# A change to a kernel

A Trainium2 kernel in raw Bass. Each change is traced through the code before it is run; then its result is given, and at the end why.

## The inputs

The reference program's inputs, by name, type and shape:

~~~text
x: float32 [16, 256, 256]
ctx_768: float32 [16, 120, 192]
L0_attn_in_proj_w: float32 [4, 768, 256]
L0_attn_in_proj_b: float32 [4, 768]
L0_attn_out_proj_w: float32 [4, 256, 256]
L0_attn_out_proj_b: float32 [4, 256]
L0_attn_ffn1_w: float32 [4, 1024, 256]
L0_attn_ffn1_b: float32 [4, 1024]
L0_attn_ffn2_w: float32 [4, 256, 1024]
L0_attn_ffn2_b: float32 [4, 256]
L0_attn_ln1_w: float32 [4, 256]
L0_attn_ln1_b: float32 [4, 256]
L0_attn_ln2_w: float32 [4, 256]
L0_attn_ln2_b: float32 [4, 256]
L0_attn_final_w: float32 [256]
L0_attn_final_b: float32 [256]
L0_xattn_Wq: float32 [256, 256]
L0_xattn_bq: float32 [256]
L0_xattn_Wk: float32 [192, 256]
L0_xattn_bk: float32 [256]
L0_xattn_Wv: float32 [192, 256]
L0_xattn_bv: float32 [256]
L0_xattn_W1: float32 [256, 512]
L0_xattn_b1: float32 [512]
L0_xattn_W2: float32 [512, 256]
L0_xattn_b2: float32 [256]
L0_ffn_W1: float32 [8, 256, 1024]
L0_ffn_b1: float32 [8, 1024]
L0_ffn_W2: float32 [8, 1024, 256]
L0_ffn_b2: float32 [8, 256]
L0_ffn_Wr: float32 [256, 8]
L0_ffn_br: float32 [8]
~~~

## The kernel

This version passes the check below. Parts that the changes do not touch are left out, as marked.

~~~python
from contextlib import ExitStack
import concourse.bass as bass
from concourse import mybir
ALU = mybir.AluOpType
ACT = mybir.ActivationFunctionType
AX = mybir.AxisListType
F32 = mybir.dt.float32
F16 = mybir.dt.float16
BF16 = mybir.dt.bfloat16
P = 128
D = 256
KD = D // P
B, T = 16, 256
N_TOK = B * T
GT = 512
NG = N_TOK // GT
TT = GT // P
GB = GT // T
L = 4
H, HD = 16, 16
F = 1024
KF = F // P
C = 4
S, E_CTX = 120, 192
# ... lines 25 to 29 left out
R_MAX = 63
class Signal:
    def __init__(self, sem, per, unit=1):
        self.sem, self.per, self.unit = sem, per, unit
    def credit(self):
        return self.per * self.unit
    def after(self, n, k=None):
        k = self.per if k is None else k
        return n * (self.per * self.unit) + (self.per + k) * self.unit
# ... lines 39 to 41 left out
    def __init__(self, sem, per, unit=1, spent=None):
        self.sem, self.start = (spent.sem, spent.after(L * NG - 1)) if spent else (sem, 0)
# ... lines 44 to 50 left out
    last = None
# ... lines 52 to 58 left out
class NormBuffers:
    def __init__(self, sb, name, gate):
# ... lines 61 to 64 left out
        self.half = sb(f"{name}_half", [P, TT], mybir.dt.int32)
# ... lines 66 to 72 left out
def norm_root(dve, buf, steps, value):
# ... lines 74 to 81 left out
    dve.tensor_scalar(buf.half[:, :], buf.var[:, :].bitcast(mybir.dt.int32), 1, None,
                      ALU.logical_shift_right).then_inc(steps, 1)
    dve.wait_ge(steps, value(k + 2))
    dve.tensor_scalar(buf.root[0][:, :].bitcast(mybir.dt.int32), buf.half[:, :], -1.0, float(0x5F3759DF),
# ... lines 86 to 108 left out
def send_high(sp, high, QS, KS, m, queries, keys, done):
    for dst, tile, width, firsts in ((QS, 2 * m, queries, (0, 2)), (KS, 2 * m + 1, keys, (0, 1))):
        for first in firsts:
            sp.dma_start(dst[first:P:4, 4 * m:4 * m + 4, 0:width], high[:, tile, 0:width]).then_inc(done.sem, 16)
def send_low(sp, low, QS, KS, m, queries, keys, done):
    for dst, tile, width, first in ((QS, 2 * m, queries, 1), (KS, 2 * m + 1, keys, 2)):
        sp.dma_start(dst[first:P:4, 4 * m:4 * m + 4, 0:width], low[:, tile, 0:width]).then_inc(done.sem, 16)
def send_maximum(sp, mrow, QS, c, done):
    sp.dma_start(QS[R_MAX:P:P // 2, 2 * c:2 * c + 2, :], mrow[c % 2][:, :]).then_inc(done.sem, 16)
class CrossStart:
# ... lines 119 to 121 left out
    def __init__(self, sb, sem, shared, dram):
        self.shared, self.dram, self.x, self.z = shared, dram, shared["x"], shared["z"]
        self.w_half = shared["w_half"]
        assert KF2 * D == KD * F2
        at, self.views = 0, {}
# ... lines 127 to 140 left out
        self.half = sb("c_half_bits", [P, n], mybir.dt.int32)
        self.root = [sb(f"c_root{i}", [P, n], F32) for i in range(2)]
        def sig(name, per, unit=1):
            return Signal(sem("c_" + name), per, unit)
        self.s_const, self.s_w_in, self.s_w_hi, self.s_w_lo, self.s_qb, self.s_zeros = (
# ... lines 146 to 149 left out
        self.zf, self.mix, self.z1 = sig("zf", TT), sig("mix", 3), sig("z1", TT)
    def load_constants(self, sp):
        sp.dma_start(self.rows[:, :], self.dram["cross_rows"].partition_broadcast(P)).then_inc(self.s_const, 16)
        sp.dma_start(self.cols[:, :], self.dram["cross_cols"]).then_inc(self.s_const, 16)
        sp.dma_start(self.ctx32[:, :, :], self.dram["ctx"][:, :, 0:GB * S]).then_inc(self.ctx_in.sem, 16)
    def load_x0(self, sp, n):
        sp.dma_start(self.x0, self.dram["x"][n * GT:(n + 1) * GT].rearrange("(t p) d -> p t d", p=P))\
          .then_inc(self.x0_in.sem, 16)
    def load_weights(self, sp, i):
        if i > 0:
            sp.wait_ge(self.s_w_in, 16 * i)
        sp.dma_start(self.w_raw[i], self.dram["cross_weights"][:, slice(*self.SPLITS[i])]).then_inc(self.s_w_in, 16)
    def load_key_rows(self, sp):
        sp.wait_ge(self.s_const, 16 * 2)
        sp.dma_start(self.shared["KS"][3:P:4, :, :], self.dram["cross_key_rows"]).then_inc(self.s_const, 16)
# ... lines 165 to 173 left out
    def query_bias(self, dve):
        dve.wait_ge(self.s_const, 16 * 2)
        dve.tensor_scalar(self.qbias[:, :], self.cols[:, 0:4:2], HD ** -0.5, None, ALU.mult).then_inc(self.s_qb, 1)
# ... lines 177 to 181 left out
    def joint_root(self, dve, n):
        stats, mean_var, var, square, slope, half, root, rooted = (
            self.stats, self.mean_var, self.var, self.square, self.slope, self.half, self.root, self.rooted)
# ... lines 185 to 194 left out
        dve.tensor_scalar(half[:, :], var[:, :].bitcast(mybir.dt.int32), 1, None, ALU.logical_shift_right)\
           .then_inc(rooted.sem, 1)
        dve.wait_ge(rooted.sem, rooted.after(n, k + 2))
        dve.tensor_scalar(root[0][:, :].bitcast(mybir.dt.int32), half[:, :], -1.0, float(0x5F3759DF),
# ... lines 199 to 222 left out
    def sum_stats(self, dve, n):
        dve.wait_ge(self.mix.sem, self.mix.after(n))
# ... lines 225 to 231 left out
    def add_first(self, pool, n, i):
# ... lines 233 to 236 left out
        pool.wait_ge(self.mix.sem, self.mix.after(n, i))
        second, op = ((self.row["fw"], ALU.mult), (self.row["fb"], ALU.add), (None, ALU.add))[i]
        second = self.x0 if second is None else second.unsqueeze(1).to_broadcast([P, TT, D])
        pool.tensor_tensor(self.z[0][:, :, :], self.z[0][:, :, :], second, op).then_inc(self.mix.sem, 1)
def decoder(nc, sb, sem, psum, shared, dram):
    x, ident, ident16, QS, KS, VS = (shared[k] for k in ("x", "ident", "ident16", "QS", "KS", "VS"))
    W, M, SC, O = psum["W"], psum["M"], psum["S"], psum["O"]
    start = shared["start"]
    END_OF = L * NG - 1
    CH = 512
# ... lines 247 to 252 left out
    at = 0
# ... lines 254 to 256 left out
        at += k * cols
    NH32 = 4
    rows = shared["spare"][:, NH32 * GT:NH32 * GT + 2 * D].rearrange("p (i n) -> p i n", i=2)
    value_cols, value_cols_in = shared["value_cols"], shared["value_cols_in"]
    cols = sb("cols", [P, 20], F32)
    AHEAD_COLS = 8
    qbias = sb("qbias", [P, 2], F32)
# ... lines 264 to 270 stand in the diff
    QK = shared["QK"]
    qk32 = shared["qk32"]
    mx, mrow, PR, OTs, On, oT = (shared[k] for k in ("mx", "mrow", "PR", "OTs", "On", "oT"))
    rden = shared["rden"]
    h32 = shared["spare"][:, 0:NH32 * GT].rearrange("p (m n) -> p m n", m=NH32)
    hT = [sb(f"hT_{h}", [P, KF, GT], F16) for h in range(2)]
    def sig(name, per, unit=1):
        return Signal(sem("d_" + name), per, unit)
    s_const, s_rows, s_x_first, s_x = sem("d_const"), sem("d_rows_in"), sem("d_x_first"), sem("d_x_in")
    s_init, s_masks = sem("d_init"), sem("d_masks")
    raw_in, w_hi, w_lo = [sig(f"raw_in{i}", NCH // NRAW, 16) for i in range(NRAW)], sig("w_hi", NCH), sig("w_lo", NCH)
    ahead_in, qb_ready, row_in, back_in = sig("ahead_in", 1, 16), sig("qb_ready", 1), \
        [sig(f"row_in{i}", 1, 16) for i in range(2)], sig("back_in", 1, 16)
    ln1_steps, z1 = sig("ln1_steps", NORM_STEPS), sig("z1", TT)
    T1_ps, xh1, xf1, xl1 = sig("T1_ps", KD), sig("xh1", KD), sig("xf1", KD), sig("xl1", KD)
    V_ps, v_f = sig("V_ps", 2), sig("v_f", 2)
    QK_ps, qk_h, qk_f, qk_l = sig("QK_ps", 4), sig("qk_h", 4), sig("qk_f", 4), sig("qk_l", 4)
    heads_in = [sig(f"heads_in{m}", 6, 16) for m in range(2)]
    ST = 3
# ... lines 290 to 295 stand in the diff
    xb1, xb2 = sig("xb1", 1), sig("xb2", 1)
    ln2_steps, z2 = sig("ln2_steps", NORM_STEPS), sig("z2", TT)
    T2_ps, xh2, xf2, xl2 = sig("T2_ps", KD), sig("xh2", KD), sig("xf2", KD), sig("xl2", KD)
    H_ps, h_f, h_h = sig("H_ps", KF), sig("h_f", KF), sig("h_h", KF)
    h_l = [sig(f"h_l{i}", KF // 2) for i in range(2)]
    Y_ps, y_x = sig("Y_ps", TT), sig("y_x", TT)
    shared["spent"] = {"H_ps": H_ps, "h_f": h_f, "h_h": h_h, "h_l": h_l[0], "Y_ps": Y_ps, "y_x": y_x, "xo": xo,
# ... lines 303 to 313 left out
    def tiles_of(ahead, front, back, tail):
        a, f, b, t = ((lambda *x, on=on: [(stage, k) for stage, *ks in x for k in ks] if on else [])
                      for on in (ahead, front, back, tail))
# ... lines 317 to 364 left out
        at = n // NG * KD + k
        return value_cols[:, at:at + 1]
    def group(g, off):
        return (g + off) % NG if isinstance(g, int) else g + off
    block_ctx = ExitStack()
    block = block_ctx.enter_context(nc.Block())
    @block.sync
    def _(sp):
        for s in (*raw_in, ahead_in, *row_in, back_in, *heads_in, *m_in, start.x0_in, start.ctx_in):
            sp.sem_inc(s.sem, s.credit())
# ... lines 375 to 381 stand in the diff
            part_from_wait(sp, shared["sp_gate"])
            sp.wait_ge(qk_h.sem, qk_h.after(n, 2 * m + 2))
            send_high(sp, QK[0], QS, KS, m, GT, GT, heads_in[m])
        def heads_low(n, m):
            sp.wait_ge(S_ps.sem, S_ps.after(n - 1, 2 * ST * (m + 1)))
            part_from_wait(sp, shared["sp_gate"])
            sp.wait_ge(qk_l.sem, qk_l.after(n, 2 * m + 2))
            send_low(sp, QK[1], QS, KS, m, GT, GT, heads_in[m])
        def maximum(n, c):
            sp.wait_ge(mrow_in.sem, mrow_in.after(n, c + 1))
            send_maximum(sp, mrow, QS, c, m_in[c % 2])
        def raw(l, chunks):
            for i in chunks:
# ... lines 395 to 399 left out
                sp.dma_start(w_raw[i % NRAW][:, :], dram["weights"][bass.ds(l, 1), :, i * CH:(i + 1) * CH]
                             .rearrange("a p n -> (a p) n")).then_inc(raw_in[i % NRAW].sem, 16)
        def columns(l, part, done):
            sp.dma_start(cols[:, part], dram["cols"][bass.ds(l, 1), :, part].rearrange("a p c -> (a p) c"))\
# ... lines 404 to 411 left out
        def row(l, i):
            last = (xb1, xb2)[i]
            sp.wait_ge(last.sem, last.after(l * NG - 1))
            part_from_wait(sp, shared["sp_gate"])
            sp.dma_start(rows[:, i, :], dram["rows"][bass.ds(l, 1), i, :].rearrange("a n -> (a n)")
# ... lines 417 to 422 left out
        def body(kind, n, g, swap, l, ahead, front, back, tail):
# ... lines 424 to 431 left out
            if kind is PRE:
                sp.dma_start(QS[3:P:4, :, :], dram["query_rows"]).then_inc(s_rows, 16)
                sp.dma_start(KS[3:P:4, :, :], dram["key_rows"]).then_inc(s_rows, 16)
                sp.dma_start(x[:, TT:, :], xd[:, TT:]).then_inc(s_x, 16)
            if front:
                maximum(n, 2)
            if ahead:
# ... lines 439 to 444 left out
            if front:
                maximum(n, 3)
            if ahead:
# ... lines 448 to 450 left out
            if ahead:
# ... lines 452 to 460 left out
            if kind is TAIL:
# ... lines 462 to 464 left out
                sp.wait_ge(xb1.sem, xb1.after(END_OF))
                sp.wait_ge(xb2.sem, xb2.after(END_OF))
                start.load_weights(sp, 1)
            if kind is END:
                sp.wait_ge(start.mix.sem, start.mix.after(0))
                start.load_x0(sp, 1)
                for s in h_l:
# ... lines 472 to 475 left out
    def _(pe):
        for s in (T1_ps, V_ps, QK_ps, M_ps, MT_ps, S_ps, O_ps, OS_ps, OT_ps, OP_ps, T2_ps, H_ps, Y_ps):
            pe.sem_inc(s.sem, s.credit())
        pe.wait_ge(s_const, 16 * 2)
# ... lines 480 to 502 left out
        def diagonals(bank_pair, r, s, first, half):
            blocks = bank_pair[:, r * GT:(r + 1) * GT]
            if s < 2:
                at = first + half * HALF
                return blocks.rearrange("p (i k) -> p i k", i=2)[:, :, at:at + HALF]
            return blocks.rearrange("p (x k) -> p x k", x=4)[:, :, half * HALF:(half + 1) * HALF]
        def unit_columns(r, s):
            times = 2 if s < 2 else 4
            return ident_b[64 * r:64 * r + HALF, :].unsqueeze(1).to_broadcast([HALF, times, HALF])
        def row_scores(n, c, s):
            if c % 2 == 0 and s == 0:
                pe.wait_ge(heads_in[c // 2].sem, heads_in[c // 2].after(n))
            pe.wait_ge(mx_in.sem, mx_in.after(n, ST * c + s))
            for i, b in ((0, s), (1, s)) if s < 2 else ((0, 0), (0, 1), (1, 0), (1, 1)):
                q, keys, at = (b * T + P, T, i * T) if s < 2 else (b * T, P, i * T + b * P)
                for r in range(2):
                    pe.matmul(M[:, r * GT + at:r * GT + at + keys], QS[64 * r:64 * r + R_MAX, 2 * c + i, q:q + P],
                              KS[64 * r:64 * r + R_MAX, 2 * c + i, b * T:b * T + keys], start=at == 0, stop=False)
            for half in range(2):
                for r in range(2):
                    last = pe.matmul(diagonals(M, r, s, P, half), mask_q[64 * r:64 * r + HALF, half, :],
                                     unit_columns(r, s), start=False, stop=half == 1)
            last.then_inc(M_ps.sem, 1)
        def key_scores(n, c, s):
            if s == 0:
                pe.wait_ge(m_in[c % 2].sem, m_in[c % 2].after(n, c // 2 + 1))
            pe.wait_ge(p_in.sem, p_in.after(n, ST * c + s))
# ... lines 530 to 541 stand in the diff
            pe.wait_ge(mx_in.sem, mx_in.after(n, ST * (c + 1)))
            pe.matmul(bank[0:C * TT, 0:P], mx[c % 2].rearrange("p h t -> p (h t)"), ident16[:, :], start=True, stop=True)\
              .then_inc(MT_ps.sem, 1)
# ... lines 545 to 551 stand in the diff
                for u in range(C):
                    at = (u % 2) * GT + (u // 2) * T
                    pe.matmul(O[32 * u:32 * u + 32, b * T:(b + 1) * T], VS[:, 2 * b, C * c + u, :],
                              probs[:, b, at:at + T], start=True, stop=False)
                for u in range(C):
                    at = (u % 2) * GT + (u // 2) * T + b * P
                    last = pe.matmul(O[32 * u:32 * u + 32, b * T + P:(b + 1) * T], VS[:, 2 * b + 1, C * c + u, :],
                                     probs[:, 2, at:at + P], start=False, stop=True)
            last.then_inc(O_ps.sem, 1)
        def turn_outputs(kind, n, t):
# ... lines 562 to 564 left out
            for c in range(C):
# ... lines 566 to 581 left out
        def shrunk(kind, n, t):
            bank = free_tile(pe, kind, n, "Y", t)
            if t == 0:
                pe.wait_ge(h_h.sem, h_h.after(n - 2))
                for s in h_l:
# ... lines 587 to 589 left out
        def body(kind, n, g, swap, l, ahead, front, back, tail):
            if kind is PRE:
                pe.wait_ge(s_rows, 16 * 2)
                pe.wait_ge(s_masks, 1)
            if kind is HEAD:
                pe.wait_ge(s_init, 1)
            if front:
# ... lines 597 to 602 left out
            if front:
# ... lines 604 to 607 left out
            if front:
# ... lines 609 to 613 left out
            if ahead:
                pe.wait_ge(z1.sem, z1.after(n + 1))
                turn(kind, n, "T1", 0, T1_ps, z[0])
            if front:
# ... lines 618 to 623 left out
            if front:
                row_scores(n, 3, 0)
                key_scores(n, 1, 0)
            if ahead:
# ... lines 628 to 632 left out
            if front:
# ... lines 634 to 639 left out
            if ahead:
# ... lines 641 to 644 left out
            if front:
                key_scores(n, 1, 2)
                row_scores(n, 3, 2)
            if ahead:
# ... lines 649 to 651 left out
            if front:
# ... lines 653 to 661 left out
            if ahead:
                row_scores(n + 1, 0, 0)
            if front:
# ... lines 665 to 667 left out
            if ahead:
                queries_keys(kind, n, 3)
            if front:
                key_scores(n, 3, 0)
            if ahead:
# ... lines 673 to 675 left out
            if front:
                key_scores(n, 3, 1)
            if ahead:
                row_scores(n + 1, 0, 2)
            if front:
                attend(n, 2)
                key_scores(n, 3, 2)
            if ahead:
# ... lines 684 to 689 left out
            if ahead:
# ... lines 691 to 694 left out
            if ahead:
# ... lines 696 to 702 left out
            if ahead:
                turn_maxima(kind, n, n + 1, 1)
            if front:
# ... lines 706 to 710 left out
    def _(act):
        for s in (w_hi, xf1, xh1, v_f, qk_f, qk_h, mrow_in, p_in, o_in, oh, xf2, xh2, h_f, h_h):
# ... lines 713 to 736 left out
        def query_key(kind, n, m, out, done):
# ... lines 738 to 740 left out
            act.activation(out, tile(kind, "QK", m)[:, :], ACT.Identity, bias=bias,
                           scale=(HD ** -0.5 if query else 1.0) / WS).then_inc(done.sem, 1)
        def query_key_high(kind, n, m):
            if m == 0:
                act.wait_ge(heads_in[0].sem, heads_in[0].after(n - 1))
                act.wait_ge(heads_in[1].sem, heads_in[1].after(n - 1))
                act.wait_ge(qk_l.sem, qk_l.after(n - 1))
            query_key(kind, n, m, QK[0][:, m, :], qk_h)
        def query_key_full(kind, n, m):
            act.wait_ge(qk_l.sem, qk_l.after(n, m - 1))
            query_key(kind, n, m, qk32[:, m % 2, :], qk_f)
        def values(kind, n, k):
# ... lines 753 to 755 left out
            act.activation(VS[:, 2 * k:2 * k + 2, :, 0:HD],
# ... lines 757 to 779 left out
        def max_row(kind, n, c):
            act.wait_ge(MT_ps.sem, MT_ps.after(n, c + 1))
            act.wait_ge(m_in[c % 2].sem, m_in[c % 2].after(n, c // 2))
            act.activation(mrow[c % 2][:, :], tile(kind, "MT", c)[0:C * TT, 0:P], ACT.Copy).then_inc(mrow_in.sem, 1)
# ... lines 784 to 789 left out
        def gelu(kind, n, m):
            act.wait_ge(H_ps.sem, H_ps.after(n - 1, m + 1))
            if m >= NH32:
                act.wait_ge(h_l[0].sem, h_l[0].after(n - 1, m - NH32 + 1))
            else:
                act.wait_ge(h_l[1].sem, h_l[1].after(n - 2, m + 1))
            act.activation(h32[:, m % NH32, :], tile(kind, "H", m)[:, :], ACT.Gelu,
                           bias=cols[:, COL["f1b"] + m:COL["f1b"] + m + 1], scale=1.0 / WS).then_inc(h_f.sem, 1)
        def exps(n, c, s):
            if s == 0:
                act.wait_ge(O_ps.sem, O_ps.after(n, c - 1))
            act.wait_ge(S_ps.sem, S_ps.after(n, ST * c + s + 1))
            act.activation(PR[c % 2][:, s, :], SC[:, :], ACT.Exp).then_inc(p_in.sem, 1)
# ... lines 803 to 807 left out
        def body(kind, n, g, swap, l, ahead, front, back, tail):
            if kind is HEAD:
                act.wait_ge(s_init, 1)
            if front:
# ... lines 812 to 821 left out
            if ahead:
# ... lines 823 to 825 left out
            if front:
# ... lines 827 to 829 left out
            if ahead:
                norm1_high(kind, n + 1, 0)
            if front:
                exps(n, 1, 0)
            if ahead:
                norm1(kind, n + 1, 1)
                norm1_high(kind, n + 1, 1)
            if front:
# ... lines 838 to 840 left out
            if ahead:
# ... lines 842 to 848 left out
            if front:
                exps(n, 1, 2)
            if ahead:
# ... lines 852 to 854 left out
            if front:
# ... lines 856 to 863 left out
            if front:
# ... lines 865 to 868 left out
            if front:
                exps(n, 3, 0)
            if ahead:
# ... lines 872 to 874 left out
            if ahead:
                query_key_high(kind, n + 1, 3)
            if front:
# ... lines 878 to 891 left out
            if ahead:
# ... lines 893 to 901 left out
            if ahead:
# ... lines 903 to 905 left out
            if front:
# ... lines 907 to 917 left out
    def _(dve):
        for s in (w_lo, qb_ready, ln1_steps, z1, xl1, mx_in, rd_in, on_in, ol, xo, ln2_steps, z2, xl2, y_x, h_l[1],
# ... lines 920 to 928 left out
        def hidden_low(n, m):
# ... lines 930 to 933 left out
            dve.tensor_tensor(hT[1][:, m, :], h32[:, m % NH32, :], hT[0][:, m, :], ALU.subtract)\
               .then_inc(h_l[1].sem, 1)
        def query_bias(l):
            dve.wait_ge(ahead_in.sem, ahead_in.after(l))
            dve.tensor_scalar(qbias[:, :], cols[:, 0:4:2], HD ** -0.5, None, ALU.mult).then_inc(qb_ready.sem, 1)
# ... lines 939 to 947 left out
        def outputs(kind, n, t):
# ... lines 949 to 952 left out
            dve.reciprocal(rden[:, t, :], bank[:, :, HD]).then_inc(rd_in.sem, 1)
            dve.wait_ge(rd_in.sem, rd_in.after(n - 1, t + 1))
            dve.tensor_tensor(On[:, t, :].rearrange("p (h d) -> p h d", h=H), bank[:, :, 0:HD],
                              rden[:, t, :].unsqueeze(2).to_broadcast([P, H, HD]), ALU.mult)\
               .then_inc(on_in.sem, 1)
        def attended(kind, n, g, k):
            if k == 0:
                dve.wait_ge(xb1.sem, xb1.after(n - 1))
# ... lines 961 to 963 left out
        def shrunk(kind, n, g, t):
            if t == 0:
                dve.wait_ge(xb2.sem, xb2.after(n - 2))
# ... lines 967 to 985 left out
        def maxima(n, c, s):
            dve.wait_ge(M_ps.sem, M_ps.after(n, ST * c + s + 1))
            if s == 0:
                dve.wait_ge(MT_ps.sem, MT_ps.after(n, c - 1))
            if s < 2:
                out, src = mx[c % 2][:, :, 2 * s + 1], M[:, :].rearrange("p (h k) -> p h k", h=C)
            else:
                out = mx[c % 2][:, :, 0:TT:2]
                src = M[:, :].rearrange("p (h b k) -> p h b k", h=C, b=GB)
            dve.tensor_reduce(out, src, AX.X, ALU.max, negate=True).then_inc(mx_in.sem, 1)
        def body(kind, n, g, swap, l, ahead, front, back, tail):
            if kind is PRE:
                dve.wait_ge(s_x_first, 16)
                norm1(0, 0)
                dve.memset(VS[:, :, :, :], 1.0).then_inc(s_init, 1)
                dve.wait_ge(s_const, 16 * 2)
# ... lines 1002 to 1009 stand in the diff
                maxima(n, 2, 0)
            if back:
                outputs(kind, n, 0)
                outputs(kind, n, 1)
                outputs(kind, n, 2)
                outputs(kind, n, 3)
            if swap == 1:
                weights(l, "qkv")
            if front:
# ... lines 1019 to 1021 left out
            if front:
# ... lines 1023 to 1025 left out
            if ahead:
# ... lines 1027 to 1031 left out
            if front:
                maxima(n, 3, 0)
            if ahead:
# ... lines 1035 to 1038 left out
            if front:
# ... lines 1040 to 1042 left out
            if front:
# ... lines 1044 to 1055 left out
            if ahead:
# ... lines 1057 to 1059 left out
            if ahead:
# ... lines 1061 to 1063 left out
            if ahead:
# ... lines 1065 to 1069 left out
            if ahead:
# ... lines 1071 to 1093 left out
            if kind is TAIL:
                start.first_scaled(dve, 1)
                start.query_bias(dve)
                start.weights_low(dve, 0)
            if kind is END:
                start.weights_low(dve, 1)
        all_bodies(dve, body)
# ... lines 1101 to 1108 stand in the diff
            if m == 0:
                pool.wait_ge(heads_in[0].sem, heads_in[0].after(n - 1))
                pool.wait_ge(heads_in[1].sem, heads_in[1].after(n - 1))
            pool.tensor_tensor(QK[1][:, m, :], qk32[:, m % 2, :], QK[0][:, m, :], ALU.subtract).then_inc(qk_l.sem, 1)
        def hidden_low(n, m):
            pool.wait_ge(h_h.sem, h_h.after(n - 1, m + 1))
            pool.wait_ge(h_f.sem, h_f.after(n - 1, m + 1))
            if m == 0:
                pool.wait_ge(Y_ps.sem, Y_ps.after(n - 2))
            pool.tensor_tensor(hT[1][:, m, :], h32[:, m % NH32, :], hT[0][:, m, :], ALU.subtract).then_inc(h_l[0].sem, 1)
        def add_row(g, row, done):
            for t in range(TT):
                last = pool.tensor_tensor(x[:, bass.ds(g * TT + t, 1), :], x[:, bass.ds(g * TT + t, 1), :],
# ... lines 1122 to 1131 stand in the diff
                pool.wait_ge(z2.sem, z2.after(n - 1))
                add_row(group(g, -1), 1, xb2)
            if front:
                if swap == 2:
# ... lines 1136 to 1143 stand in the diff
                hidden_low(n, 2)
                hidden_low(n, 3)
            if kind is LAST:
                pool.wait_ge(start.s_const, 16 * 2)
                for i in range(3):
                    start.add_first(pool, 0, i)
            if kind is TAIL:
# ... lines 1151 to 1154 left out
def cross(nc, sb, sem, psum, shared, dram):
    x, ident, ident16, QS, KS, VS = (shared[k] for k in ("x", "ident", "ident16", "QS", "KS", "VS"))
    W, M, SC, O = psum["W"], psum["M"], psum["S"], psum["O"]
    QK, qk32, mx, mrow, PR, OTs, On, oT, rden = (
        shared[k] for k in ("QK", "qk32", "mx", "mrow", "PR", "OTs", "On", "oT", "rden"))
    weight, weight_ws = shared["expert_weight"], shared["expert_weight_ws"]
    xT_f32 = dram["xT_f32"]
# ... lines 1162 to 1176 left out
    def sig(name, per, unit=1):
        return Signal(sem("c_" + name), per, unit)
    s_const, s_w_in, s_w_hi, s_w_lo, s_qb = start.s_const, start.s_w_in, start.s_w_hi, start.s_w_lo, start.s_qb
    x0_in, ctx_in = start.x0_in, start.ctx_in
    zf, mix, z1, z1b = start.zf, start.mix, start.z1, sig("z1b", 1)
# ... lines 1182 to 1185 left out
    QK_ps, qk_f, qk_h, qk_l = sig("QK_ps", 4), sig("qk_f", 4), sig("qk_h", 4), sig("qk_l", 4)
    heads_in = [sig(f"heads_in{m}", 6, 16) for m in range(2)]
    CH = GB
    CS = 4 * S
    M_ps, mx_in = sig("M_ps", CH * C), sig("mx_in", CH * C)
    MT_ps, mrow_in = sig("MT_ps", C), sig("mrow_in", C)
    m_in = [sig(f"m_in{i}", C // 2, 16) for i in range(2)]
    S_ps, p_in, O_ps, o_in = sig("S_ps", CH * C), sig("p_in", CH * C), sig("O_ps", C), sig("o_in", C)
    OS_ps, rd_in, on_in = sig("OS_ps", TT), sig("rd_in", TT), sig("on_in", TT)
    OT_ps, oh, ol = sig("OT_ps", KD), sig("oh", KD), sig("ol", KD)
    H_ps, h_f, h_h, h_l = sig("H_ps", KF2), sig("h_f", KF2), sig("h_h", KF2), sig("h_l", KF2)
# ... lines 1197 to 1225 left out
        before = AT[stage, n, k] - R
# ... lines 1227 to 1234 left out
    def _(sp):
        for s in (*heads_in, *m_in, xT_out):
            sp.sem_inc(s.sem, s.credit())
        def load_x0(n):
            if n > 1:
                sp.wait_ge(mix.sem, mix.after(n - 1))
                sp.dma_start(x0[:, :, :], dram["x"][n * GT:(n + 1) * GT].rearrange("(t p) d -> p t d", p=P))\
                  .then_inc(x0_in.sem, 16)
        def load_context(n):
            if n > 0:
                sp.wait_ge(ctx_h.sem, ctx_h.after(n - 1))
                sp.wait_ge(ctx_l.sem, ctx_l.after(n - 1))
                sp.dma_start(ctx32[:, :, :], dram["ctx"][:, :, n * (GB * S):(n + 1) * (GB * S)])\
                  .then_inc(ctx_in.sem, 16)
        def heads_high(n, m):
# ... lines 1250 to 1252 left out
            send_high(sp, QK[0], QS, KS, m, GT, GB * S, heads_in[m])
        def heads_low(n, m):
            sp.wait_ge(S_ps.sem, S_ps.after(n - 1, 2 * CH * (m + 1)))
            part_from_wait(sp, shared["sp_gate"])
            sp.wait_ge(qk_l.sem, qk_l.after(n, 2 * m + 2))
            send_low(sp, QK[1], QS, KS, m, GT, GB * S, heads_in[m])
        def maximum(n, c):
            sp.wait_ge(mrow_in.sem, mrow_in.after(n, c + 1))
            send_maximum(sp, mrow, QS, c, m_in[c % 2])
# ... lines 1262 to 1267 left out
        def first_expert(i):
            sp.wait_ge(O_ps.sem, O_ps.after(NG - 1, C - 1 + i))
            sp.dma_start(expert_raw(shared, i), dram["expert_weights"][0, :, i * KD * F:(i + 1) * KD * F])\
# ... lines 1271 to 1298 left out
    def _(pe):
        for s in (T1_ps, V_ps, QK_ps, M_ps, MT_ps, S_ps, O_ps, OS_ps, OT_ps, H_ps, Y_ps, T2_ps, R_ps):
            pe.sem_inc(s.sem, s.credit())
        pe.wait_ge(s_const, 16 * 3)
# ... lines 1303 to 1320 left out
        def row_scores(n, c, b):
# ... lines 1322 to 1324 left out
            for q in range(2):
                for i in range(2):
                    for r in range(2):
                        at = r * GT + (2 * i + q) * S
                        last = pe.matmul(M[:, at:at + S],
                                         QS[64 * r:64 * r + R_MAX, 2 * c + i, b * T + q * P:b * T + (q + 1) * P],
                                         KS[64 * r:64 * r + R_MAX, 2 * c + i, b * S:(b + 1) * S], start=True, stop=True)
            last.then_inc(M_ps.sem, 1)
        def turn_maxima(n, c):
            bank = free_tile(pe, "MT", n, c)
            pe.wait_ge(mx_in.sem, mx_in.after(n, CH * (c + 1)))
            pe.matmul(bank[0:C * TT, 0:P], mx[c % 2].rearrange("p h t -> p (h t)"), ident16[:, :], start=True, stop=True)\
              .then_inc(MT_ps.sem, 1)
        def key_scores(n, c, b):
            if b == 0:
                pe.wait_ge(m_in[c % 2].sem, m_in[c % 2].after(n, c // 2 + 1))
            pe.wait_ge(p_in.sem, p_in.after(n, CH * c + b))
            for i in range(2):
                for r in range(2):
                    at = r * GT + i * T
                    last = pe.matmul(SC[0:S, at:at + T], KS[64 * r:64 * r + R_MAX + 1, 2 * c + i, b * S:(b + 1) * S],
                                     QS[64 * r:64 * r + R_MAX + 1, 2 * c + i, b * T:(b + 1) * T], start=True, stop=True)
            last.then_inc(S_ps.sem, 1)
        def attend(n, c):
            if c == 0:
                pe.wait_ge(v_f.sem, v_f.after(n))
            pe.wait_ge(p_in.sem, p_in.after(n, CH * (c + 1)))
            pe.wait_ge(o_in.sem, o_in.after(n, c))
            for b in range(GB):
                for u in range(C):
                    at = (u % 2) * GT + (u // 2) * T
                    last = pe.matmul(O[32 * u:32 * u + 32, b * T:(b + 1) * T], VS[0:S, 2 * (n % 2) + b, C * c + u, :],
                                     PR[c % 2][0:S, b, at:at + T], start=True, stop=True)
# ... lines 1358 to 1375 left out
        def turn_outputs(n, t):
# ... lines 1377 to 1379 left out
            for c in range(C):
# ... lines 1381 to 1389 left out
        def outputs(n, k):
# ... lines 1391 to 1394 left out
            if k == 0:
                pe.wait_ge(h_h.sem, h_h.after(n))
                pe.wait_ge(h_l.sem, h_l.after(n))
# ... lines 1398 to 1489 left out
    def _(act):
        for s in (ctx_h, xh1, v_f, qk_f, qk_h, mrow_in, p_in, o_in, oh, h_f, h_h, xh2, xf2, powers):
            act.sem_inc(s.sem, s.credit())
        act.wait_ge(s_const, 16 * 3)
# ... lines 1494 to 1504 left out
        def query_key(n, m, out, done):
# ... lines 1506 to 1508 left out
            act.activation(out[:, m % 2 if out is qk32 else m, 0:width], work("QK", n, m)[:, 0:width], ACT.Identity,
                           bias=qbias[:, m // 2:m // 2 + 1] if query else cols[:, m:m + 1],
                           scale=(HD ** -0.5 if query else 1.0) / WS).then_inc(done.sem, 1)
        def query_key_full(n, m):
            act.wait_ge(qk_l.sem, qk_l.after(n, m - 1))
# ... lines 1514 to 1518 left out
        def values(n, b):
            act.wait_ge(O_ps.sem, O_ps.after(n - 2))
            act.wait_ge(V_ps.sem, V_ps.after(n))
            act.activation(VS[0:S, 2 * (n % 2) + b, :, 0:HD],
                           work("V", n, 0)[0:S, b * D:(b + 1) * D].rearrange("p (h d) -> p h d", h=H),
                           ACT.Copy, scale=1.0 / WS).then_inc(v_f.sem, 1)
        def max_row(n, c):
            act.wait_ge(MT_ps.sem, MT_ps.after(n, c + 1))
            act.wait_ge(m_in[c % 2].sem, m_in[c % 2].after(n, c // 2))
            act.activation(mrow[c % 2][:, :], work("MT", n, c)[0:C * TT, 0:P], ACT.Copy).then_inc(mrow_in.sem, 1)
        def exps(n, c, b):
# ... lines 1530 to 1532 left out
            act.activation(PR[c % 2][0:S, b, :], SC[0:S, :], ACT.Exp).then_inc(p_in.sem, 1)
# ... lines 1534 to 1543 left out
        def hidden_full(n, m):
            act.wait_ge(H_ps.sem, H_ps.after(n, m + 1))
            act.wait_ge(h_l.sem, h_l.after(n - 1, m + 1))
            act.activation(h32[:, m, :], work("H", n, m)[:, :], ACT.Relu,
                           bias=cols[:, 4 + m:5 + m], scale=1.0 / WS).then_inc(h_f.sem, 1)
        def hidden_high(n, m):
            act.wait_ge(H_ps.sem, H_ps.after(n, m + 1))
            if m == 0:
                act.wait_ge(Y_ps.sem, Y_ps.after(n - 1))
                act.wait_ge(h_l.sem, h_l.after(n - 1))
# ... lines 1554 to 1675 left out
    def _(dve):
        for s in (xl1, mx_in, rd_in, on_in, ol, y_in, z2, xl2, route):
            dve.sem_inc(s.sem, s.credit())
        dve.wait_ge(s_const, 16 * 3)
# ... lines 1680 to 1694 left out
        def outputs(n, t):
# ... lines 1696 to 1699 left out
            dve.reciprocal(rden[:, t, :], bank[:, :, HD]).then_inc(rd_in.sem, 1)
# ... lines 1701 to 1838 left out
    def _(pool):
        for s in (ctx_l, qk_l, h_l, z1b):
            pool.sem_inc(s.sem, s.credit())
        pool.wait_ge(s_const, 16 * 3)
# ... lines 1843 to 1850 left out
        def hidden_low(n, m):
# ... lines 1852 to 1855 left out
            pool.tensor_tensor(hT[1][:, m, :], h32[:, m, :], hT[0][:, m, :], ALU.subtract).then_inc(h_l.sem, 1)
# ... lines 1857 to 1870 left out
        def query_key_low(n, m):
# ... lines 1872 to 1876 left out
            pool.tensor_tensor(QK[1][:, m, 0:width], qk32[:, m % 2, 0:width], QK[0][:, m, 0:width],
                               ALU.subtract).then_inc(qk_l.sem, 1)
# ... lines 1879 to 1937 left out
    at = shared["spare"][:, :].bitcast(F16)[:, h * PRODUCTS * GT:(h + 1) * PRODUCTS * GT]
    return at.rearrange("p (i n) -> p i n", i=PRODUCTS)
def expert_half(shared, h):
    at = (shared["QS"], shared["KS"])[h].rearrange("p j n -> p (j n)")[:, 0:PRODUCTS * QUARTER]
    return at.rearrange("p (i n) -> p i n", i=PRODUCTS)
def experts(nc, sb, sem, banks, shared, dram, out):
# ... lines 1944 to 1954 left out
    B = pair_blocks(shared)
# ... lines 1956 to 1979 left out
    h_f, h_h, h_l = (count(name, 4, of=name) for name in ("h_f", "h_h", "h_l"))
# ... lines 1981 to 2001 left out
    def _(sp):
        sp.dma_start(b1[:, :, :], dram["expert_b1"]).then_inc(s_b1, 16)
        def load_bias(e):
            wait(sp, bias_x, (e - 2) * NP + NP - 1)
            sp.dma_start(b2[e % 2][:, 0, :], dram["expert_b2"][e * D:(e + 1) * D].partition_broadcast(P))\
              .then_inc(b2_in[e % 2].sem, 16)
        def load_first(e):
# ... lines 2009 to 2012 left out
            sp.dma_start(expert_raw(shared, 0), dram["expert_weights"][e, :, 0:KD * F]).then_inc(raw_in[0].sem, 16)
        def load_second(e):
# ... lines 2015 to 2018 left out
            sp.dma_start(expert_raw(shared, 1), dram["expert_weights"][e, :, KD * F:]).then_inc(raw_in[1].sem, 16)
        def load_pair(p):
            for s in x_lo:
                wait(sp, s, p - 2)
            sp.dma_start(stage[:, :, :], dram["xT_f32"][:, :, p * 2 * GT:(p + 1) * 2 * GT]).then_inc(stage_in.sem, 16)
# ... lines 2024 to 2043 left out
    def _(pe):
# ... lines 2045 to 2064 left out
        def outputs(r, u):
# ... lines 2066 to 2076 left out
            if u % TT == 0:
                wait(pe, h_l, r, 3 if u == 0 else 4)
# ... lines 2079 to 2162 left out
    def _(dve):
# ... lines 2164 to 2185 left out
        def add(r, n):
# ... lines 2187 to 2193 left out
            if n in (1, 5, 4, 3):
                wait(dve, h_l, r - 2, {1: 1, 5: 2, 4: 3, 3: 4}[n])
# ... lines 2196 to 2316 left out
    def _(pool):
# ... lines 2318 to 2343 left out
        def low(r, j):
# ... lines 2345 to 2347 left out
            pool.tensor_tensor(hT[r % 2][1][:, f, part], h32[r % 2][:, j, :], hT[r % 2][0][:, f, part], ALU.subtract)\
                .then_inc(h_l.sem, 1)
# ... lines 2350 to 2362 left out
def build(nc, dram, out):
    with ExitStack() as ctx:
        def sem(name):
            return ctx.enter_context(nc.semaphore(name))
        def sb(name, shape, dt):
            return ctx.enter_context(nc.sbuf_tensor(name, shape, dt))
        M, SC = (ctx.enter_context(nc.psum_tensor(name, [P, 2 * GT], F32)) for name in ("maxima_pair", "scores_pair"))
        rest = [ctx.enter_context(nc.psum_tensor(f"bank{i}", [P, GT], F32)) for i in range(4)]
        psum = {"W": rest[0:3], "M": M, "S": SC, "O": rest[3]}
        banks = [M[:, 0:GT], M[:, GT:], SC[:, 0:GT], SC[:, GT:], *(bank[:, :] for bank in rest)]
# ... lines 2373 to 2378 left out
        shared["QS"], shared["KS"] = (sb(name, [P, H // 2, GT], F16) for name in ("QS", "KS"))
        shared["VS16"] = sb("VS", [P, 2 * TT * H * 2 * HD], F16)
# ... lines 2381 to 2383 left out
        shared["PR"] = [sb(f"PR{i}", [P, 3, 2 * GT], F32) for i in range(2)]
        dram = {**dram, "xT_f32": nc.dram_tensor("xT_f32", (P, KD, N_TOK), F32, kind="Internal").ap()}
        with ExitStack() as att:
            def sa(name, shape, dt):
                return att.enter_context(nc.sbuf_tensor(name, shape, dt))
            shared["QK"] = [sa(f"QK{h}", [P, 4, GT], F16) for h in range(2)]
            shared["qk32"] = sa("qk32", [P, 2, GT], F32)
            shared["mx"] = [sa(f"mx{i}", [P, C, TT], F16) for i in range(2)]
            shared["mrow"] = [sa(f"mrow{i}", [C * TT, P], F16) for i in range(2)]
            shared["OTs"] = sa("OTs", [P, C, GT], F32)
# ... lines 2394 to 2401 left out
            shared["start"] = CrossStart(sa, sem, shared, dram)
            with ExitStack() as own:
                decoder(nc, lambda *a: own.enter_context(nc.sbuf_tensor(*a)), sem, psum, shared, dram)
            with ExitStack() as own:
                cross(nc, lambda *a: own.enter_context(nc.sbuf_tensor(*a)), sem, psum, shared, dram)
        with ExitStack() as own:
            experts(nc, lambda *a: own.enter_context(nc.sbuf_tensor(*a)), sem, banks, shared, dram, out)
def constants():
    import numpy as np
    slopes = (2.0 ** (-0.5)) ** np.arange(1, H + 1)
    alibi = (slopes.astype(np.float32)[:, None] * (np.arange(GT) % T)[None]).astype(np.float32)
# ... lines 2413 to 2419 stand in the diff
    query_rows[:, 0:2] = 1
    for r in range(2):
        key_rows[r, 0], key_rows[r, 1] = high[r::2], low[r::2]
    key_rows[:, HD - 1] = cross_key_rows[:, HD - 1] = 1
    extra = {"query_rows": query_rows, "key_rows": key_rows, "cross_key_rows": cross_key_rows}
    return {
        "ident": np.eye(P, dtype=np.float32), "masks": masks,
        **{name: a.reshape(2 * HD, H // 2, GT) for name, a in extra.items()},
    }
def laid_out(inputs):
    import numpy as np
    f = {k.replace("L0_", ""): np.asarray(v) for k, v in inputs.items()}
    def stationary(w):
        return w.reshape(-1, P, w.shape[1]).transpose(1, 0, 2).reshape(P, -1)
    def columns(b):
        return b.reshape(-1, P).T
    order = np.concatenate([(i * H + 8 * m + r + 2 * np.arange(4)[None]) * HD + np.arange(HD)[:, None]
                            for m in range(2) for i in range(2) for r in range(2)]).ravel()
    weights = np.stack([np.concatenate([
        stationary(f["attn_in_proj_w"][l][np.append(order, np.arange(2 * D, 3 * D))].T),
        stationary(f["attn_out_proj_w"][l].T),
        stationary(f["attn_ffn1_w"][l].T), stationary(f["attn_ffn2_w"][l].T)], 1) for l in range(L)])
    cols = np.stack([np.concatenate([
        columns(f["attn_in_proj_b"][l][order]), columns(f["attn_ln1_w"][l]), columns(f["attn_ln1_b"][l]),
        columns(f["attn_ln2_w"][l]), columns(f["attn_ln2_b"][l]), columns(f["attn_ffn1_b"][l])], 1) for l in range(L)])
    rows = np.stack([f["attn_out_proj_b"], f["attn_ffn2_b"]], 1)
    value_cols = np.concatenate([*(columns(b[2 * D:]) for b in f["attn_in_proj_b"]), columns(f["xattn_bv"])], 1)
    wide = [(0, D - E_CTX), (0, 0)]
    heads = order.reshape(4, P)
    cross_weights = np.concatenate([
        stationary(f["xattn_Wq"][:, heads[0::2].ravel() % D]),
        stationary(np.pad(f["xattn_Wk"], wide)[:, heads[1::2].ravel() % D]),
        stationary(np.pad(f["xattn_Wv"], wide)), stationary(f["xattn_W1"]), stationary(f["xattn_W2"]),
        stationary(f["ffn_Wr"])], 1)
    both = np.concatenate([f["xattn_bq"], f["xattn_bk"]])
    cross_cols = np.concatenate([columns(both[order]), columns(f["xattn_b1"])], 1)
    cross_rows = np.concatenate([f[k] for k in ("attn_final_w", "attn_final_b", "xattn_b2", "ffn_br")])
    ctx = np.pad(f["ctx_768"].reshape(B * S, E_CTX).T, wide).reshape(KD, P, B * S).transpose(1, 0, 2)
    expert_weights = np.stack([np.concatenate([stationary(f["ffn_W1"][e]), stationary(f["ffn_W2"][e])], 1)
# ... lines 2459 to 2464 left out
def kernel(**inputs):
    import numpy as np
# ... lines 2467 to 2469 left out
    arrays, dram = {}, {}
    for name, a in {**laid_out(inputs), **constants()}.items():
        a = np.ascontiguousarray(a)
        arrays[f"in_{name}"] = a
        dram[name] = nc.dram_tensor(f"in_{name}", a.shape, mybir.dt.from_np(a.dtype), kind="ExternalInput").ap()
    out = nc.dram_tensor("out", (B, T, D), F32, kind="ExternalOutput").ap()
    build(nc, dram, out)
    r = run_bass_kernel_spmd(nc, [arrays], core_ids=[0])
    return r.results[0]["out"]
~~~

## The check

Each version is built for the chip and then run in the instruction-level simulator with its race detector on. The run must end, and the outputs must be finite and agree with the reference within bounds. A version can fail by a data race, a semaphore race, a deadlock, NaN or inf, wrong values, a read of memory that it has not written, or a refusal by the build. The simulator fills memory that was never written with NaN and refuses most reads of bytes that still belong to an earlier tile.

## Change 1, to the kernel above

~~~diff
--- before.py
+++ after.py
@@ -264,7 +264,6 @@
     COL = {"qkb": 0, "ln1w": 4, "ln1b": 6, "ln2w": 8, "ln2b": 10, "f1b": 12}
     HALF = P // 2
     mask_q = sb("mask_q", [P, 2, P], BF16)
-    mask_k = sb("mask_k", [P, 2, P], BF16)
     ident_b = sb("ident_b", [P, HALF], BF16)
     z, xT32, xT = (shared[k] for k in ("z", "xT32", "xT"))
     norm_buf = [NormBuffers(sb, f"norm{i + 1}", shared["dve_gate"]) for i in range(2)]
@@ -290,6 +289,7 @@
     M_ps, mx_in = sig("M_ps", ST * C), sig("mx_in", ST * C)
     MT_ps, mrow_in, m_in = sig("MT_ps", C), sig("mrow_in", C), [sig(f"m_in{i}", C // 2, 16) for i in range(2)]
     S_ps, p_in, O_ps, o_in = sig("S_ps", ST * C), sig("p_in", ST * C), sig("O_ps", C), sig("o_in", C)
+    past = sig("past", ST * C)
     OS_ps, rd_in, on_in = sig("OS_ps", TT), sig("rd_in", TT), sig("on_in", TT)
     OT_ps, oh, ol = sig("OT_ps", KD), sig("oh", KD), sig("ol", KD)
     OP_ps, xo = sig("OP_ps", 2), sig("xo", 2)
@@ -375,7 +375,7 @@
         xd = dram["x"].rearrange("(n p) d -> p n d", p=P)
         sp.dma_start(x[:, 0:TT, :], xd[:, 0:TT]).then_inc(s_x_first, 16)
         sp.dma_start(ident[:, :], dram["ident"]).then_inc(s_const, 16)
-        sp.dma_start(z[1].rearrange("p t d -> p (t d)")[:, 0:4 * P + HALF], dram["masks"]).then_inc(s_const, 16)
+        sp.dma_start(z[1].rearrange("p t d -> p (t d)")[:, 0:2 * P + HALF], dram["masks"]).then_inc(s_const, 16)
         sp.dma_start(value_cols[:, :], dram["value_cols"]).then_inc(value_cols_in, 16)
         def heads_high(n, m):
             sp.wait_ge(S_ps.sem, S_ps.after(n - 1, 2 * ST * (m + 1)))
@@ -530,12 +530,9 @@
             for i, b in ((0, s), (1, s)) if s < 2 else ((0, 0), (0, 1), (1, 0), (1, 1)):
                 k, queries, at = (b * T, T, i * T) if s < 2 else (b * T + P, P, i * T + b * P)
                 for r in range(2):
-                    pe.matmul(SC[:, r * GT + at:r * GT + at + queries], KS[64 * r:64 * r + R_MAX + 1, 2 * c + i, k:k + P],
-                              QS[64 * r:64 * r + R_MAX + 1, 2 * c + i, k:k + queries], start=at == 0, stop=False)
-            for half in range(2):
-                for r in range(2):
-                    last = pe.matmul(diagonals(SC, r, s, 0, half), mask_k[64 * r:64 * r + HALF, half, :],
-                                     unit_columns(r, s), start=False, stop=half == 1)
+                    last = pe.matmul(SC[:, r * GT + at:r * GT + at + queries],
+                                     KS[64 * r:64 * r + R_MAX + 1, 2 * c + i, k:k + P],
+                                     QS[64 * r:64 * r + R_MAX + 1, 2 * c + i, k:k + queries], start=True, stop=True)
             last.then_inc(S_ps.sem, 1)
         def turn_maxima(kind, body_n, n, c):
             bank = free_tile(pe, kind, body_n, "MT", c)
@@ -545,7 +542,7 @@
         def attend(n, c):
             if c == 0:
                 pe.wait_ge(v_f.sem, v_f.after(n))
-            pe.wait_ge(p_in.sem, p_in.after(n, ST * (c + 1)))
+            pe.wait_ge(past.sem, past.after(n, ST * (c + 1)))
             pe.wait_ge(o_in.sem, o_in.after(n, c))
             probs = PR[c % 2]
             for b in range(GB):
@@ -1002,8 +999,7 @@
                 flat = z[1].rearrange("p t d -> p (t d)")
                 dve.tensor_copy(ident16[:, :], ident[:, :])
                 dve.tensor_copy(mask_q[:, :, :], flat[:, 0:2 * P].rearrange("p (a k) -> p a k", a=2))
-                dve.tensor_copy(mask_k[:, :, :], flat[:, 2 * P:4 * P].rearrange("p (a k) -> p a k", a=2))
-                dve.tensor_copy(ident_b[:, :], flat[:, 4 * P:4 * P + HALF]).then_inc(s_masks, 1)
+                dve.tensor_copy(ident_b[:, :], flat[:, 2 * P:2 * P + HALF]).then_inc(s_masks, 1)
             if swap == 1:
                 query_bias(l)
             if front:
@@ -1101,8 +1097,15 @@
         dve.wait_ge(y_x.sem, y_x.after(L * NG - 1))
     @block.gpsimd
     def _(pool):
-        for s in (qk_l, h_l[0], xb1, xb2, start.mix):
+        for s in (past, qk_l, h_l[0], xb1, xb2, start.mix):
             pool.sem_inc(s.sem, s.credit())
+        nothing = pool.to_reg(0.0)
+        def past_only(n, c, s):
+            pool.wait_ge(p_in.sem, p_in.after(n, ST * c + s + 1))
+            x = 4 if s < 2 else 8
+            blocks = PR[c % 2][:, s, :].rearrange("p (x q) -> p x q", x=x)[:, :, 0:P]
+            pool.affine_select(blocks, blocks, [[0, x], [1, P]], base=0, channel_multiplier=-1, compare_op=ALU.is_ge,
+                               fill=nothing).then_inc(past.sem, 1)
         def query_key_low(n, m):
             pool.wait_ge(qk_h.sem, qk_h.after(n, m + 1))
             pool.wait_ge(qk_f.sem, qk_f.after(n, m + 1))
@@ -1122,10 +1125,21 @@
                                           rows[:, row, :].unsqueeze(1), ALU.add)
             last.then_inc(done.sem, 1)
         def body(kind, n, g, swap, l, ahead, front, back, tail):
+            if front:
+                for s in range(ST):
+                    past_only(n, 0, s)
+                past_only(n, 1, 0)
+                past_only(n, 1, 1)
             if ahead:
                 query_key_low(n + 1, 0)
                 query_key_low(n + 1, 1)
+            if front:
+                past_only(n, 1, 2)
+            if ahead:
                 query_key_low(n + 1, 2)
+            if front:
+                for s in range(ST):
+                    past_only(n, 2, s)
             if back:
                 if swap == 3:
                     pool.wait_ge(row_in[1].sem, row_in[1].after(l))
@@ -1136,8 +1150,12 @@
                     pool.wait_ge(row_in[0].sem, row_in[0].after(l))
                 pool.wait_ge(z1.sem, z1.after(n))
                 add_row(g, 0, xb1)
+                past_only(n, 3, 0)
             if ahead:
                 query_key_low(n + 1, 3)
+            if front:
+                past_only(n, 3, 1)
+                past_only(n, 3, 2)
             if back:
                 hidden_low(n, 0)
                 hidden_low(n, 1)
@@ -2413,7 +2431,7 @@
     high = alibi.astype(np.float16)
     low = (alibi - high.astype(np.float32)).astype(np.float16)
     i, at = np.arange(P)[:, None] % (P // 2), np.arange(P)[None]
-    masks = [at < i, at < i + P // 2, at > i, at > i + P // 2]
+    masks = [at < i, at < i + P // 2]
     masks = np.concatenate([np.where(m, np.float32(-1e38), np.float32(0)) for m in masks]
                            + [(i == at[:, :P // 2]).astype(np.float32)], 1)
     query_rows, key_rows, cross_key_rows = (np.zeros((2, HD, H // 2, GT), np.float16) for _ in range(3))
~~~

### Trace

1. Hunks in order.
   - `mask_k` is dropped.
   - `past = sig("past", ST * C)` is a new semaphore, 12 increments a group.
   - The `masks` DMA into `z[1]` narrows from 4P+64 to 2P+64 columns.
   - `key_scores` loses its mask matmuls into `SC`, and every score matmul gets `start=True, stop=True`.
   - `attend` waits on `past` instead of `p_in`.
   - The DVE copies of `mask_k` go and `ident_b` is read from column 2P.
   - Pool gets the credit for `past`, a register `nothing`, and `past_only`, an in-place `affine_select` on `PR`.
   - The Pool body gets twelve `past_only` calls.
   - `masks` in `constants` keeps two entries.

2. Constants. `masks` now has 2 arrays of 128 columns and a 64-column identity, so 320. The DMA destination `0:2 * P + HALF` is 320. DVE reads `0:2 * P` into `mask_q` and `2 * P:2 * P + HALF` into `ident_b`. The names and bytes agree. Nothing printed reads `mask_k` any more. SBUF only shrinks here.

3. PSUM. Does `start=True` on every matmul damage a neighbour? For s=2, four matmuls land in each bank of `SC` at columns 0, 128, 256, 384. The Trainium skill's PSUM page says `first_mm` clears bits over the bank, not data. Each matmul is a whole group on its own columns, so no later matmul needs the cleared bits. For s<2 the columns are 0 and 256, width 256. All 512 columns are written in each bank before `S_ps` rises, by the last matmul, and TensorE matmuls complete in order. Closed by `last.then_inc(S_ps.sem, 1)`.

4. Geometry of the select. For s=0, `at = i * T`, with bank offset r·512: the 1024 columns are four blocks of 256 queries, keys 0..127 of batch 0. Only the first 128 queries of a block need the triangle, and `x = 4` with `[:, :, 0:P]` takes exactly those. s=1 is the same for batch 1. For s=2, `at = i * T + b * P` gives eight 128-query blocks for keys 128..255, and `x = 8` covers them all. The value is q − p, kept where ≥ 0, so key p survives when p ≤ q. The pattern `[[0, x], [1, P]]` has the shape of `blocks`. The removed `mask_k` (`at > i`) had query on the partition and key on the free index after the product, so the same future keys are meant. The triangle is right.

5. Legality. `PR` is SBUF fp32, so Pool may access it. The Trainium skill does not say anything about `affine_select` or a fill register, and that is left as unseen builder behaviour.

6. Handoff. `past.after(n, k)` = 12n + 12 + k. At n=0, c=0, `attend` waits for 15: credit 12 plus three selects. At c=3 it waits for 24. Per front body Pool issues (0,0..2), (1,0), (1,1), (1,2), (2,0..2), (3,0), (3,1), (3,2): twelve, in rising order. Each Q7 core works in order, and an instruction completes when all eight have finished, so counts match chunks. The line `past_only(n, 3, 0)` stands under the `if front:` that holds `add_row(g, 0, xb1)`, so no trip is skipped.

7. Can ScalarE overwrite `PR[c % 2]` under Pool or PE? `exps(n, c, 0)` waits `O_ps.after(n, c - 1)`, so attend c−2 is done, which itself waited for the three selects of c−2. The removed `p_in` wait in `attend` is implied, because `past_only` waits `p_in.after(n, ST * c + s + 1)`. Pool's in-place access is therefore ordered on both sides.

8. Deadlock. Pool now stops on exps(n,1,1) before `query_key_low(n + 1, 0)`. On PE, `row_scores(n + 1, 0, 0)` needs `heads_in[0]` of n+1, hence qk_l of tiles 0 and 1; the key scores of chunk 1 come before that on PE. `exps(n, 3, 0)` precedes `query_key_high(n + 1, 3)` on ScalarE, matching Pool's (3,0) before tile 3. `attend(n, 2)` needs (2,2), which Pool runs after tile 2. The order of the `gelu` calls (those with `m >= NH32` wait on `h_l[0]`) against exps(n,3,1) and (3,2) lies in omitted lines. No cycle shows in the printed ones.

9. Values before the select. The key scores used to get −1e38 before `exps`; now `act.activation(PR[c % 2][:, s, :], SC[:, :], ACT.Exp)` sees raw future scores. What is their size? Row 63 of the query side carries the negated maximum, and that maximum comes from `row_scores`, which still masks with `mask_q`. So it is the maximum over allowed keys only. Future keys are not bounded by it.

10. ALiBi numbers. `alibi` is slope × key position, with slopes `(2.0 ** (-0.5)) ** np.arange(1, H + 1)`: the first is 0.7071. It grows with the key, so future keys get the larger bias. For query 0 the only allowed key is 0, so the maximum is its plain score. Key 127 in the same block has bias 0.7071·127 = 89.80. The exponent is 89.80 plus the difference of the two q·k products. fp32 exp overflows above 88.72. Key 126 gives 89.10, also above; key 125 gives 88.39, just below. Query 1 has an allowed maximum with bias at most 0.71, so key 127 stands near 89.1.

11. Could the q·k part always hold it down? It would have to be below −1.08 for key 127 at query 0, for the steepest head, in all 16 sequences and 4 layers. A product difference centred near zero will not do that. So +inf is written to `PR` by the activation.

12. Does the inf reach an output? `affine_select` replaces by fill instead of multiplying, so entry (p=127, q=0) becomes 0 and attend never reads it. The final numbers would then stay finite and right. Yet an inf does arise on the way, in an instruction's result, whereas the old form kept all masked values finite with −1e38. Whether the simulator stops at a non-finite intermediate is not printed.

13. Weighing. Layout, counts and buffer handoff hold. The sole certain abnormality is the exp overflow of the steepest head at the first queries of a block, met at the first `exps` of group 0. The unseen `gelu` order is a weaker risk. The forecast is that inf on the way is caught; if intermediates are not checked, the version should pass, since the select discards it.

Verdict before the run: it produces NaN or inf (chance of passing: 38 in 100).

### Result

The version produced NaN or inf.

~~~text
NonfiniteError: dt.float32@scores_pair_set:[[1024, 128], [1, 1024]]_acted has 4 nonfinite elements, 0.0030517578125%
~~~

## Trying a fix

Step 10 found this: the 4 nonfinite elements of `scores_pair` after `ACT.Exp` fit its three overflowing entries, plus one from product differences. Both masks left feed `mask_q`; a finite allowed entry there raises only the row maximum, and softmax cancels the shift. The select stays.

~~~diff
--- before.py
+++ after.py
@@ -2433,5 +2433,5 @@
     i, at = np.arange(P)[:, None] % (P // 2), np.arange(P)[None]
     masks = [at < i, at < i + P // 2]
-    masks = np.concatenate([np.where(m, np.float32(-1e38), np.float32(0)) for m in masks]
+    masks = np.concatenate([np.where(m, np.float32(-1e38), np.float32(40)) for m in masks]
                            + [(i == at[:, :P // 2]).astype(np.float32)], 1)
     query_rows, key_rows, cross_key_rows = (np.zeros((2, HD, H // 2, GT), np.float16) for _ in range(3))
~~~

Each query's maximum now reaches at least its best allowed score in the diagonal block plus 40, so the worst exponent falls from about 90 to 50. Allowed weights shrink by at most exp(-40), near 4e-18, which fp32 `PR` holds; the denominator shrinks alike. 40 is exact in BF16, and the larger F16 maximum rounds equally for all keys. No semaphore changes. The order of `past_only` against left-out `gelu` calls remains the main risk. Chance of passing: 82 in 100.

The patched version passed the check.

The run confirms that adding 40 to the allowed entries of `mask_q` keeps the results of `ACT.Exp` finite in the check and the outputs within bounds; it was not run on a chip. The patch cures the fault, and the whole change stays. It gives up some low range in `PR`, and the bound is not absolute: a product difference above about 39 could still overflow. Clamping `SC` before `ACT.Exp` is another place.

## Why change 1 failed

The rule comes from the message: the check stops at a nonfinite result of an activation, even one that a later instruction discards. So the argument of `ACT.Exp` has to be bounded for the masked keys too, and after the change only the subtracted maximum was left to bound it. In the passing kernel the `mask_k` matmuls into `SC` protected `exps`.

On a chip (not run) the inf would arise too. Whether it harms turns on `affine_select` replacing by `fill`, as the code intends.

The trace in hindsight. The forecast was right. Steps 9 and 10 decided it. One detail of step 4 is false: `mask_k` itself has the query on its partition and the key on its free index, but after the product the key is on the partition of `SC` and the query on the free index; the conclusion that the triangle is right stands. Step 11 rested on a guess about the size of the q·k products, which the four elements bear out. Step 12 left open whether the checker stops on intermediates; the message settles that it does. Step 8 rested on omitted lines about `gelu`; the patched version keeps the same Pool order and ran to its end in the simulator, which closes that doubt there. Step 5 left the behaviour of `affine_select` open, and steps 4 and 12 assumed it; the patched version uses it unchanged and its outputs agree with the reference.

To carry over. When a mask is moved from before an exp to after it, bound the largest masked score against the maximum actually subtracted, including any position bias that grows towards the masked side.
